# A change to a kernel

A Trainium2 kernel in raw Bass. Each change is traced through the code before it is run; then its result is given, and at the end why.

## The inputs

From the reference program:

~~~python
kernel_name = 'mk_adaln_ffn_d2_seqx_r8_9b0f8c'
~~~

The reference program's inputs, by name, type and shape:

~~~text
x: float32 [64, 32, 512]
cond_128: float32 [64, 128]
fside_S_0: float32 [32]
L0_cond_W0: float32 [128, 128]
L0_cond_b0: float32 [128]
L0_cond_W1: float32 [128, 128]
L0_cond_b1: float32 [128]
L0_cond_W2: float32 [128, 8]
L0_cond_b2: float32 [8]
L0_cond_weight: float32 [8, 32, 32, 1]
L0_cond_bias_k: float32 [8, 32]
L0_ffn_gate_w: int32 [512, 1792]
L0_ffn_gate_z: int32 [4, 1792]
L0_ffn_gate_s: float32 [4, 1792]
L0_ffn_up_w: int32 [512, 1792]
L0_ffn_up_z: int32 [4, 1792]
L0_ffn_up_s: float32 [4, 1792]
L0_ffn_down_w: int32 [1792, 512]
L0_ffn_down_z: int32 [14, 512]
L0_ffn_down_s: float32 [14, 512]
L1_cond_weight: float32 [32, 8, 9]
L1_cond_c_weight: float32 [32, 128]
L1_ffn_gate: float32 [8, 16]
L1_ffn_kernel: float32 [512, 512]
L1_ffn_bias: float32 [512]
L1_ffn_lora_A: float32 [16, 32, 512]
L1_ffn_lora_B: float32 [16, 512, 32]
L1_ffn_lora_A_shared: float32 [32, 512]
L1_ffn_lora_B_shared: float32 [512, 32]
~~~

## The kernel

This version passes the check below. Parts that the changes do not touch are left out, as marked.

~~~python
from contextlib import ExitStack
import concourse.bass as bass
from concourse import mybir
F32 = mybir.dt.float32
F32R = mybir.dt.float32r
I32 = mybir.dt.int32
ALU = mybir.AluOpType
ACT = mybir.ActivationFunctionType
AX = mybir.AxisListType
P = 128
B, S, H = 64, 32, 512
I = 1792
G = H // P
IT = I // P
TOK = 512
TB = B * S // TOK
BB = TOK // S
UNITS = TB * IT
PH = 4
C = H // P
KX = 8
NL, R = 16, 32
GB = 8
QB = 4
NQ = B // QB
BANKS = 8
LAG = 2
HBUF = LAG + 1
SLOTS = 4
AHEAD = 5
MIX_AT = 8
START = dict(w0=128, emb=B, b0=1, w1=128, b1=1, w2=KX, b2=KX, cw=128, fside=1)
CONV_W = 3 * P
KEEP = dict(ident=128, delta=32, wmix=2 * 32, gate=4 * GB, sgu=IT * 2 * G, sd=C * IT, bias=C, bk=32, sha=PH * R)
def spans(widths):
    at, out = 0, {}
    for name, w in widths.items():
        out[name] = (at, at + w)
        at += w
    return out, at
START_AT, START_W = spans(START)
KEEP_AT, KEEP_W = spans(KEEP)
def ring_order():
    out = []
    def add(engine, *tile):
        out.append((tile, engine))
    def codes(it):
        for kind in range(3):
            add("dve", "zero", it, kind)
    codes(0)
    add("act", "hid", 0)
    add("act", "hid", 1)
    add("act", "logit")
    add("dve", "ctx")
    add("dve", "att")
    add("act", "agg", 0)
    codes(1)
    for c in range(G):
        add("dve", "mix", 0, c)
    for it in range(2, AHEAD):
        add("act", "agg", it - 1)
        codes(it)
    for u in range(UNITS + LAG - 1):
        tb, it = divmod(u, IT)
        for g in range(G):
            prep = u + AHEAD < IT
            if u < UNITS:
                add("act" if g == 0 else "dve", "gate", u, g)
                if g == 2 and tb + 1 < TB and MIX_AT < it <= MIX_AT + G:
                    add("dve", "mix", tb + 1, it - MIX_AT - 1)
                if g == 1 and prep:
                    add("dve", "zero", u + AHEAD, 0)
                add("act" if g == 0 else "dve", "up", u, g)
                if g in (1, 2) and prep:
                    add("dve", "zero", u + AHEAD, g)
            if u >= LAG:
                add("act", "down", u - LAG, g)
    add("dve", "turn", 0)
    for q in range(NQ + 5):
        if q + 1 < NQ:
            add("dve", "turn", q + 1)
# ... lines 82 to 97 left out
def ffn_block_kernel(nc, start, keep, conv, codes, zeros, x_rows, x_phase, k_raw, lora_a, lora_b, shared_b, out):
    ring = ring_order()
    place = {tile: n for n, (tile, _) in enumerate(ring)}
    turns = {"act": 0, "dve": 0}
    freed_at = []
    for _, engine in ring:
        turns[engine] += 1
        freed_at.append((engine, turns[engine]))
    with ExitStack() as ctx:
        def sb(name, shape, dt=F32):
            return ctx.enter_context(nc.sbuf_tensor(name, shape, dt))
        def sem(name):
            return ctx.enter_context(nc.semaphore(name))
        psum = ctx.enter_context(nc.psum_tensor("psum", [P, BANKS, 512], F32))
# ... lines 112 to 114 left out
        hid = sb("hid", [P, HBUF, 2, TOK], F32R)
        resid = sb("resid", [P, B, PH, S])
        acc = sb("acc", [P, 2, 2, TOK])
        part = sb("part", [P, 3, TOK])
        blocks = sb("blocks", [P, BB // 4, P])
        load = sb("load", [P, 5120])
        agg = sb("agg", [P, TB * 4, S])
        abr = sb("abr", [64, TOK], F32R)
        convw = sb("convw", [P, 2, 3 * P], F32R)
        kc = sb("kc", [P, KEEP_W])
        onesr = sb("onesr", [64, P], F32R)
        identr = sb("identr", [3 * IT, 3 * IT], F32R)
        ones = sb("ones", [1, B])
        attrep = sb("attrep", [P, 2, B])
        att_t = sb("att_t", [KX, B])
        ctxb = sb("ctxb", [P, B])
        soft = sb("soft", [B, 4 + KX])
        def kept(name, rows=P):
            a, b = KEEP_AT[name]
            return kc[0:rows, a:b]
        wgu_v = wgu[:, :].rearrange("p (t k g i) -> p t k g i", t=IT, k=2, g=G)
        wd_v = wd[:, :].rearrange("p (t c m) -> p t c m", t=IT, c=C)
# ... lines 137 to 139 left out
        ident = kept("ident")
        acc_f = acc[:, :, :, :].rearrange("p a b t -> p (a b t)")
        def first(name, rows=P):
            a, b = START_AT[name]
            return acc_f[0:rows, a:b]
        att_wide = acc_f[0:B, 1024:1280]
        zeros_i = acc_f[0:3 * IT, 1280:1792].bitcast(I32)
        def abf(tb):
            return acc_f[0:KX, 1280:1792] if tb == 0 else load[0:KX, 4096:4608]
        hid_t = acc_f[:, 1792:1920].rearrange("p (n b) -> p n b", n=2)
        zeros_r = wgu_v[0:3 * IT, IT - 1, 1, :, :].rearrange("p g i -> p (g i)")
        stage = load[:, 0:2048].rearrange("p (s n) -> p s n", s=SLOTS)
        xrow = load[:, 2048:4096].rearrange("p (t h) -> p t h", t=4)
        chooser = load[:, 4096:5120].rearrange("p (k n) -> p k n", k=2)
        conv_f = acc_f[:, 512:512 + CONV_W]
        k_f = load[:, 0:2048]
        la_f = load[:, 2048:4096].rearrange("p (k n) -> p k n", k=4)
        lb_f = load[:, 0:2048].rearrange("p (k n) -> p k n", k=4)
# ... lines 158 to 167 left out
        start_in, keep_in, zeros_in, conv_in = sem("start_in"), sem("keep_in"), sem("zeros_in"), sem("conv_in")
        codes_in = [sem(f"codes_in{s}") for s in range(SLOTS)]
        rows_in = sem("rows_in")
        resid_in = [sem(f"resid_in{t}") for t in range(TB)]
        k_in, la_in, lb_in, shb_in = sem("k_in"), sem("la_in"), sem("lb_in"), sem("shb_in")
        stored = [sem(f"stored{i}") for i in range(3)]
        filled = sem("filled")
        freed = {"act": sem("freed_act"), "dve": sem("freed_dve")}
        memsets = sem("memsets")
        zeros_ready = sem("zeros_ready")
        warm = sem("warm")
        negmax_ready, exp_ready = sem("negmax_ready"), sem("exp_ready")
        dve_chain = sem("dve_chain")
        att_ready = sem("att_ready")
        chooser_ready = sem("chooser_ready")
        abf_ready = sem("abf_ready")
        ab_hi, ab_lo = sem("ab_hi"), sem("ab_lo")
        conv_hi, conv_lo = sem("conv_hi"), sem("conv_lo")
# ... lines 186 to 188 left out
        added = sem("added")
# ... lines 190 to 196 left out
        def bank(*tile):
            return psum[:, place[tile] % BANKS, :]
        def is_filled(eng, *tile):
            eng.wait_ge(filled, place[tile] + 1)
        def is_freed(eng, *tile):
            engine, count = freed_at[place[tile]]
            eng.wait_ge(freed[engine], count)
        def choose(eng, tb):
            if tb:
                is_filled(eng, "agg", tb - 1)
            for k in range(2):
                a = attrep[:, k, tb * BB:(tb + 1) * BB].unsqueeze(2).to_broadcast([P, BB, S])
                d = kept("delta").unsqueeze(1).to_broadcast([P, BB, S])
                last = eng.tensor_tensor(chooser[:, k, :].rearrange("p (b i) -> p b i", b=BB), a, d, ALU.mult)
            last.then_inc(chooser_ready, 1)
        block = ctx.enter_context(nc.Block())
        @block.sync
        def _(sp):
            def load_codes(it):
                for n in range(3 * it, 3 * it + 3):
                    if n >= SLOTS:
                        is_freed(sp, "zero", *divmod(n - SLOTS, 3))
                    sp.dma_start(stage[:, n % SLOTS, :].bitcast(I32), codes[n]).then_inc(codes_in[n % SLOTS], 16)
            def load_rows(tb):
                if tb:
                    sp.wait_ge(filled, place[("mix", tb - 1, G - 1)] + 1)
                sp.dma_start(xrow, x_rows[tb]).then_inc(rows_in, 16)
            sp.dma_start(acc_f[:, 0:START_W], start).then_inc(start_in, 16)
            load_codes(0)
            load_rows(0)
            load_codes(1)
            sp.dma_start(conv_f, conv).then_inc(conv_in, 16)
            for it in range(2, IT):
                load_codes(it)
                if it == 4:
                    sp.dma_start(resid[:, 0:BB, :, :], x_phase[:, 0:BB]).then_inc(resid_in[0], 16)
                if it == 9:
                    load_rows(1)
            for tb in range(1, TB):
                sp.dma_start(resid[:, tb * BB:(tb + 1) * BB, :, :],
                             x_phase[:, tb * BB:(tb + 1) * BB]).then_inc(resid_in[tb], 16)
            for tb in range(2, TB):
                load_rows(tb)
            sp.wait_ge(filled, place[("mix", TB - 1, G - 1)] + 1)
            sp.dma_start(k_f, k_raw).then_inc(k_in, 16)
            sp.dma_start(la_f, lora_a).then_inc(la_in, 16)
            sp.dma_start(shb_f, shared_b).then_inc(shb_in, 16)
            sp.wait_ge(k_lo, 1)
            sp.dma_start(lb_f, lora_b).then_inc(lb_in, 16)
            for n in range(TB * C):
                tb, c = divmod(n, C)
                is_freed(sp, "lin", tb, c)
                sp.dma_start(out[tb, c], staged[:, n % 3, :]).then_inc(stored[n % 3], 16)
            for s in range(3):
                sp.wait_ge(stored[s], 16 * len(range(s, TB * C, 3)))
        @block.tensor
        def _(pe):
            def claim(*tile):
                n = place[tile]
                if n >= BANKS:
                    engine, count = freed_at[n - BANKS]
                    pe.wait_ge(freed[engine], count)
                return psum[:, n % BANKS, :]
            def spread_zeros(it, kind):
                t = claim("zero", it, kind)
                r = kind * IT + it
                pe.matmul(t, identr[:, r:r + 1].to_broadcast([3 * IT, P]), zeros_r,
                          start=True, stop=True).then_inc(filled, 1)
            def aggregate(tb):
                t = claim("agg", tb)
                pe.wait_ge(chooser_ready, tb + 1)
                for n in range(4):
                    for k in range(2):
                        last = pe.matmul(t[:, n * S:(n + 1) * S], chooser[:, k, n * P:(n + 1) * P],
                                         kept("wmix").rearrange("p (k o) -> p k o", k=2)[:, k, :],
                                         start=(k == 0), stop=(k == 1))
                last.then_inc(filled, 1)
            def mix(tb, c):
                t = claim("mix", tb, c)
                if c == 0:
                    pe.wait_ge(rows_in, 16 * (tb + 1))
                    pe.wait_ge(ab_lo, tb + 1)
                    pe.wait_ge(blocks_ready, tb + 1)
                pe.matmul(t, onesr[:, :], abr[:, :], start=True, stop=False)
                for n in range(4):
                    last = pe.matmul(t[:, n * P:(n + 1) * P], xrow[:, n, c * P:(c + 1) * P],
                                     blocks[:, n, :], start=False, stop=(n == 3))
                last.then_inc(filled, 1)
            def project(u, kind, g):
                tb, it = divmod(u, IT)
                t = claim(("gate", "up")[kind], u, g)
                if it == 0 and kind == 0:
                    is_freed(pe, "mix", tb, g)
                if tb == 0 and g == 0:
                    is_freed(pe, "zero", it, kind)
                for half in range(2):
                    last = pe.matmul(t, wgu_v[:, it, kind, g, :], mixed_v[:, tb % 2, half, g, :],
                                     start=(half == 0), stop=(half == 1))
                last.then_inc(filled, 1)
            def down(u, c):
                it = u % IT
                t = claim("down", u, c)
                if c == 0:
                    pe.wait_ge(hid_lo, u + 1)
                    if u < IT:
                        is_freed(pe, "zero", it, 2)
                for half in range(2):
                    last = pe.matmul(t, wd_v[:, it, c, :], hid[:, u % HBUF, half, :],
                                     start=(half == 0), stop=(half == 1))
                last.then_inc(filled, 1)
            def turn(q):
                t = claim("turn", q)
                tb = q * QB // BB
                pe.wait_ge(added, (tb + 1) * IT * C)
                for j in range(QB):
                    last = pe.transpose(t[:, j * P:(j + 1) * P],
                                        resid[:, q * QB + j, :, :].rearrange("p k o -> p (k o)"), ident)
                last.then_inc(filled, 1)
            def convolve(q):
                t = claim("conv", q)
                if q == 0:
                    pe.wait_ge(conv_lo, 1)
                is_freed(pe, "turn", q)
                n = 0
                for j in range(3):
                    for w, x in ((0, 0), (0, 1), (1, 0)):
                        last = pe.matmul(t, convw[:, w, j * P:(j + 1) * P], cin[:, q % 2, x, :, j:j + P],
                                         start=(n == 0), stop=(n == 8))
                        n += 1
                last.then_inc(filled, 1)
            def turn_back(q):
                t = claim("back", q)
                is_freed(pe, "conv", q)
                for j in range(QB):
                    last = pe.transpose(t[:, j * P:(j + 1) * P], cout[:, q % 2, j, :], ident)
                last.then_inc(filled, 1)
            def gate_a(k):
                t = claim("lora_a", k)
                if k == 0:
                    pe.wait_ge(gsel_ready, 1)
                    pe.wait_ge(la_in, 16)
                for n in range(4):
                    last = pe.matmul(t[:, 0:GB * R], la_f[:, n, k * P:(k + 1) * P], gsel[:, n, :],
                                     start=(n == 0), stop=(n == 3))
                last.then_inc(filled, 1)
            def gate_b(half):
                t = claim("lora_b", half)
                if half == 0:
                    pe.wait_ge(lb_in, 16)
                for n in range(4):
                    last = pe.matmul(t, gsel[:, n, half * P:(half + 1) * P], lb_f[:, n, :],
                                     start=(n == 0), stop=(n == 3))
                last.then_inc(filled, 1)
            THREE = ((0, 0), (0, 1), (1, 0))
# ... lines 351 to 363 left out
            def linear(tb, c):
                t = claim("lin", tb, c)
                if tb == 0 and c == 0:
                    pe.wait_ge(k_lo, 1)
                    is_freed(pe, "lora_b", 1)
                    pe.wait_ge(sh_lo, 2)
                n = 0
                for k in range(PH):
                    for w, x in THREE:
                        pe.matmul(t, kr[:, w, k, c, :], lin_in[:, tb % 2, x, :, k, :],
                                  start=(n == 0), stop=False)
                        n += 1
                if c == 0:
                    is_freed(pe, "ax", tb)
                for n, (w, x) in enumerate(THREE):
                    last = pe.matmul(t, br[:, w, tb, c, :], axr[:, tb % 2, x, :], start=False, stop=(n == 2))
                last.then_inc(filled, 1)
            pe.wait_ge(zeros_ready, 1)
            for (kind, *at), _ in ring:
                if kind == "hid" and at[0] == 0:
                    pe.wait_ge(start_in, 16)
                    pe.matmul(claim("hid", 0)[:, 0:B], first("w0"), first("emb"),
                              start=True, stop=True).then_inc(filled, 1)
                elif kind == "hid":
                    is_freed(pe, "hid", 0)
                    pe.matmul(claim("hid", 1)[:, 0:B], first("w1"), hid_t[:, 0, :],
                              start=True, stop=True).then_inc(filled, 1)
                elif kind == "logit":
                    t = claim("logit")[0:B, 0:KX]
                    is_freed(pe, "hid", 1)
                    pe.wait_ge(memsets, 4)
                    pe.matmul(t, hid_t[:, 1, :], first("w2"), start=True, stop=False)
                    pe.matmul(t, ones[:, :], first("b2", 1), start=False, stop=True).then_inc(filled, 1)
                elif kind == "ctx":
                    pe.matmul(claim("ctx")[:, 0:B], first("cw"), first("emb"),
                              start=True, stop=True).then_inc(filled, 1)
                elif kind == "att":
# ... lines 401 to 405 left out
                    pe.transpose(t[0:KX, 2 * B:3 * B], att_wide[:, 0:KX * R:R], ident[0:B, 0:B])\
                      .then_inc(filled, 1)
                elif kind == "zero":
                    spread_zeros(*at)
                elif kind == "agg":
                    aggregate(*at)
                elif kind == "mix":
# ... lines 413 to 432 left out
                    linear(*at)
        @block.scalar
        def _(act):
            act.dma_start(kc[:, :], keep).then_inc(keep_in, 16)
            act.dma_start(zeros_i, zeros).then_inc(zeros_in, 16)
            act.wait_ge(memsets, 1)
            act.activation(soft[0:1, 0:1], ones[0:1, 0:1], ACT.Gelu).then_inc(warm, 1)
            act.wait_ge(start_in, 16)
            for n, b in enumerate(("b0", "b1")):
                is_filled(act, "hid", n)
                act.activation(hid_t[:, n, :], bank("hid", n)[:, 0:B], ACT.Gelu, bias=first(b))\
                   .then_inc(freed["act"], 1)
            act.wait_ge(warm, 1)
            act.activation(soft[0:1, 0:1], ones[0:1, 0:1], ACT.Exp).then_inc(warm, 1)
            act.wait_ge(negmax_ready, 1)
            act.activation(soft[:, 4:4 + KX], bank("logit")[0:B, 0:KX], ACT.Exp, bias=soft[:, 1:2],
                           accum_out=soft[:, 2:3]).then_inc(freed["act"], 1)
            def bias_hi(tb):
                act.wait_ge(abf_ready, tb + 1)
                act.wait_ge(memsets, 4)
                if tb:
                    act.wait_ge(filled, place[("mix", tb - 1, G - 1)] + 1)
                act.activation(abr[0:KX, :], abf(tb), ACT.Copy).then_inc(ab_hi, 1)
            def mixed_hi(tb, c):
                is_filled(act, "mix", tb, c)
                act.activation(mixed_v[:, tb % 2, 0, c, :], bank("mix", tb, c), ACT.Copy).then_inc(mix_hi, 1)
            def silu(u):
                is_freed(act, "gate", u, G - 1)
                g = acc[:, u % 2, 0, :]
                act.activation(g, g, ACT.Silu).then_inc(silu_done, 1)
            def first_group(u, kind):
                name = ("gate", "up")[kind]
                is_filled(act, name, u, 0)
                if u >= 2:
                    act.wait_ge(hid_lo, u - 1)
                act.activation(acc[:, u % 2, kind, :], bank(name, u, 0), ACT.Copy,
                               scale=sgu[:, u % IT, kind, 0:1]).then_inc(freed["act"], 1)
            def product_hi(u):
                act.wait_ge(prod_done, u + 1)
                act.activation(hid[:, u % HBUF, 0, :], acc[:, u % 2, 1, :], ACT.Copy).then_inc(hid_hi, 1)
            def scale_down(u, c):
                n = u * C + c
                is_filled(act, "down", u, c)
                if n >= 3:
                    act.wait_ge(added, n - 2)
                act.activation(part[:, n % 3, :], bank("down", u, c), ACT.Copy,
                               scale=sd[:, c, u % IT:u % IT + 1]).then_inc(freed["act"], 1)
            def keep_blocks(tb):
                is_filled(act, "agg", tb)
                act.activation(agg[:, 4 * tb:4 * tb + 4, :],
                               bank("agg", tb)[:, 0:4 * S].rearrange("p (n o) -> p n o", n=4), ACT.Copy)\
                   .then_inc(freed["act"], 1)
            def place_blocks(tb):
                is_freed(act, "agg", tb)
                if tb:
                    act.wait_ge(filled, place[("mix", tb - 1, G - 1)] + 1)
                for j in range(4):
                    r = slice(S * j, S * j + S)
                    last = act.activation(blocks[r, :, r], agg[r, 4 * tb:4 * tb + 4, :], ACT.Copy)
                last.then_inc(blocks_ready, 1)
            bias_hi(0)
            keep_blocks(0)
            place_blocks(0)
            for c in range(G):
                mixed_hi(0, c)
            act.wait_ge(conv_in, 16)
            act.activation(convw[:, 0, :], conv_f, ACT.Copy).then_inc(conv_hi, 1)
            for tb in range(1, TB):
                keep_blocks(tb)
            for u in range(UNITS + 1):
                tb, it = divmod(u, IT)
                if u < UNITS:
# ... lines 505 to 508 left out
                    first_group(u, 1)
                if u >= LAG:
                    scale_down(u - LAG, 0)
                if 1 <= u <= UNITS:
                    product_hi(u - 1)
                if tb + 1 < TB and MIX_AT < it <= MIX_AT + G:
                    mixed_hi(tb + 1, it - MIX_AT - 1)
                for c in range(1, C):
                    if u >= LAG:
                        scale_down(u - LAG, c)
                if tb + 1 < TB and it == MIX_AT:
                    place_blocks(tb + 1)
                if tb + 1 < TB and it == MIX_AT - 2:
                    bias_hi(tb + 1)
            def turned_hi(q):
                is_filled(act, "turn", q)
                if q == 0:
                    act.wait_ge(pads, 1)
                act.activation(cin[:, q % 2, 0, :, 1:1 + P],
                               bank("turn", q).rearrange("p (b m) -> p b m", b=QB), ACT.Copy)\
                   .then_inc(turn_hi, 1)
            def back_in_hi(q):
                is_filled(act, "back", q)
                act.activation(lin_in[:, (q // 4) % 2, 0, (q % 4) * QB:(q % 4 + 1) * QB, :, :],
                               bank("back", q).rearrange("p (b k o) -> p b k o", b=QB, k=PH), ACT.Copy)\
                   .then_inc(back_hi, 1)
# ... lines 535 to 575 left out
        def _(pool):
            pool.memset(ones[:, :], 1.0).then_inc(memsets, 1)
            pool.memset(onesr[:, :].bitcast(F32), 1.0).then_inc(memsets, 1)
            pool.memset(abr[:, :].bitcast(F32), 0.0).then_inc(memsets, 1)
            pool.memset(blocks[:, :, :], 0.0).then_inc(memsets, 1)
            is_freed(pool, "att")
            pool.wait_ge(keep_in, 16)
            for tb in range(1, TB):
                choose(pool, tb)
            for u in range(UNITS):
                tb = u // IT
                if u % IT == 0:
                    pool.wait_ge(resid_in[tb], 16)
                for c in range(C):
                    n = u * C + c
                    is_freed(pool, "down", u, c)
                    if n >= C:
                        pool.wait_ge(added, n - C + 1)
                    r = resid[:, tb * BB:(tb + 1) * BB, c, :]
                    pool.tensor_tensor(r, r, part[:, n % 3, :].rearrange("p (b o) -> p b o", b=BB),
                                       ALU.add).then_inc(added, 1)
            pool.wait_ge(added, UNITS * C)
            pool.memset(axr[0:32, :, :, 256:512].bitcast(F32), 0.0).then_inc(ax_pads, 1)
            pool.wait_ge(ax_pads, 1)
            pool.memset(axr[32:64, :, :, 0:256].bitcast(F32), 0.0).then_inc(ax_pads, 1)
        @block.vector
        def _(dve):
            steps = [0]
            def chain(ins):
                steps[0] += 1
                ins.then_inc(dve_chain, 1)
                dve.wait_ge(dve_chain, steps[0])
            def split_codes(it, kind):
                is_filled(dve, "zero", it, kind)
                n = 3 * it + kind
                dve.wait_ge(codes_in[n % SLOTS], 16 * (n // SLOTS + 1))
                if it == IT - 1 and kind == 1:
                    is_filled(dve, "zero", IT - 1, 2)
                dst = wgu_v[:, it, kind, :, :] if kind < 2 else wd_v[:, it, :, :]
                dve.tensor_tensor(dst.rearrange("p a b -> p (a b)"),
                                  stage[:, n % SLOTS, :].bitcast(I32),
                                  bank("zero", it, kind), ALU.subtract).then_inc(freed["dve"], 1)
            def bias(tb):
                if tb == 1:
                    is_filled(dve, "agg", TB - 1)
                if tb:
                    dve.wait_ge(ab_lo, tb)
                a = att_t[:, tb * BB:(tb + 1) * BB].unsqueeze(2).to_broadcast([KX, BB, S])
                b = kept("bk", KX).unsqueeze(1).to_broadcast([KX, BB, S])
                dve.tensor_tensor(abf(tb).rearrange("k (b o) -> k b o", b=BB), a, b, ALU.mult)\
                   .then_inc(abf_ready, 1)
            def bias_lo(tb):
                dve.wait_ge(ab_hi, tb + 1)
                dve.tensor_tensor(abr[32:32 + KX, :], abf(tb), abr[0:KX, :], ALU.subtract)\
                   .then_inc(ab_lo, 1)
            def mixed_lo(tb, c):
                dve.wait_ge(mix_hi, tb * G + c + 1)
                dve.tensor_tensor(mixed_v[:, tb % 2, 1, c, :], bank("mix", tb, c),
                                  mixed_v[:, tb % 2, 0, c, :], ALU.subtract).then_inc(freed["dve"], 1)
            def add_group(u, kind, g):
                name = ("gate", "up")[kind]
                is_filled(dve, name, u, g)
                is_freed(dve, name, u, g - 1)
                a = acc[:, u % 2, kind, :]
                dve.scalar_tensor_tensor(a, bank(name, u, g), sgu[:, u % IT, kind, g:g + 1], a,
                                         ALU.mult, ALU.add).then_inc(freed["dve"], 1)
            def product(u):
                dve.wait_ge(silu_done, u + 1)
                is_freed(dve, "up", u, G - 1)
                dve.tensor_tensor(acc[:, u % 2, 1, :], acc[:, u % 2, 0, :], acc[:, u % 2, 1, :],
                                  ALU.mult).then_inc(prod_done, 1)
            def product_lo(u):
                dve.wait_ge(hid_hi, u + 1)
                dve.tensor_tensor(hid[:, u % HBUF, 1, :], acc[:, u % 2, 1, :], hid[:, u % HBUF, 0, :],
                                  ALU.subtract).then_inc(hid_lo, 1)
            dve.wait_ge(zeros_in, 16)
            dve.tensor_copy(zeros_r, zeros_i)
            dve.wait_ge(keep_in, 16)
            dve.tensor_copy(identr[:, :], ident[0:3 * IT, 0:3 * IT]).then_inc(zeros_ready, 1)
            for kind in range(3):
                split_codes(0, kind)
            is_filled(dve, "logit")
            dve.wait_ge(warm, 2)
            chain(dve.reduce_max(soft[:, 0:1], bank("logit")[0:B, 0:KX], AX.X))
            dve.tensor_scalar(soft[:, 1:2], soft[:, 0:1], -1.0, None, ALU.mult).then_inc(negmax_ready, 1)
            is_filled(dve, "ctx")
            dve.tensor_scalar(ctxb[:, :], bank("ctx")[:, 0:B], first("fside"), None, ALU.add)\
               .then_inc(freed["dve"], 1)
            is_freed(dve, "logit")
            chain(dve.reciprocal(soft[:, 3:4], soft[:, 2:3]))
            dve.tensor_scalar(att_wide.rearrange("b (k i) -> b k i", k=KX),
                              soft[:, 4:4 + KX].unsqueeze(2).to_broadcast([B, KX, R]), soft[:, 3:4], None,
                              ALU.mult).then_inc(att_ready, 1)
            is_filled(dve, "att")
            dve.tensor_copy(attrep[:, :, :].rearrange("p k b -> p (k b)"), bank("att")[:, 0:2 * B])
            dve.tensor_copy(att_t[:, :], bank("att")[0:KX, 2 * B:3 * B]).then_inc(freed["dve"], 1)
            is_freed(dve, "att")
            choose(dve, 0)
            bias(0)
            dve.wait_ge(memsets, 4)
            bias_lo(0)
            for kind in range(3):
                split_codes(1, kind)
            for c in range(G):
                mixed_lo(0, c)
            dve.wait_ge(conv_hi, 1)
            dve.tensor_tensor(convw[:, 1, :], conv_f, convw[:, 0, :], ALU.subtract).then_inc(conv_lo, 1)
            for it in range(2, AHEAD):
                for kind in range(3):
                    split_codes(it, kind)
            for u in range(UNITS + 1):
                tb, it = divmod(u, IT)
                prep = u + AHEAD < IT
# ... lines 689 to 702 left out
                    mixed_lo(tb + 1, it - MIX_AT - 1)
                if u < UNITS:
                    add_group(u, 1, 2)
                    if prep:
                        split_codes(u + AHEAD, 2)
                    add_group(u, 0, 3)
                    add_group(u, 1, 3)
                if tb + 1 < TB and it == MIX_AT - 2:
                    bias(tb + 1)
                if tb + 1 < TB and it == MIX_AT - 1:
                    bias_lo(tb + 1)
                if u == UNITS - 1:
                    dve.memset(cin[:, :, :, :, 0:130:129].rearrange("p s h b e -> p (s h b) e").bitcast(F32),
                               0.0).then_inc(pads, 1)
# ... lines 717 to 798 left out
def lay_out(d):
    import numpy as np
    def padded(a, rows=P):
        a = a.reshape(a.shape[0], -1)
        return np.concatenate([a, np.zeros((rows - a.shape[0], a.shape[1]), a.dtype)]) if a.shape[0] < rows else a
    def phase_cols(a):
        return a.reshape(*a.shape[:-1], P, C).swapaxes(-1, -2)
# ... lines 806 to 816 left out
    start = dict(
        w0=d["L0_cond_W0"], w1=d["L0_cond_W1"], w2=d["L0_cond_W2"], emb=d["cond_128"].T,
        cw=np.tile(d["L1_cond_c_weight"].T, (1, PH)), b0=d["L0_cond_b0"][:, None], b1=d["L0_cond_b1"][:, None],
        fside=np.tile(d["fside_S_0"], PH)[:, None], b2=d["L0_cond_b2"][None, :])
    sgu = np.stack([d["L0_ffn_gate_s"], d["L0_ffn_up_s"]])
    keep = dict(
        ident=np.eye(P, dtype=np.float32), delta=np.tile(np.eye(S, dtype=np.float32), (P // S, 1)),
        wmix=d["L0_cond_weight"][..., 0].reshape(2, 4, S, S).transpose(1, 3, 0, 2),
        gate=np.repeat(d["L1_ffn_gate"].T.reshape(4, 4, 1, GB), R, axis=2).transpose(1, 2, 0, 3).reshape(P, 4 * GB),
        sgu=sgu.reshape(2, G, IT, P).transpose(3, 2, 0, 1),
        sd=phase_cols(d["L0_ffn_down_s"]).transpose(2, 1, 0),
        bias=d["L1_ffn_bias"].reshape(P, C), bk=d["L0_cond_bias_k"],
# ... lines 829 to 832 left out
    codes = np.concatenate([guw, dw], axis=2).reshape(IT, P, 3, 512).transpose(0, 2, 1, 3).reshape(3 * IT, P, 512)
# ... lines 834 to 841 left out
        keep=np.concatenate([padded(keep[n]) for n in KEEP], axis=1),
# ... lines 843 to 846 left out
def kernel(**inputs):
# ... lines 848 to 852 left out
    args = [nc.dram_tensor(n, a.shape, mybir.dt.from_np(a.dtype), kind="ExternalInput").ap()
            for n, a in arrays.items()]
    out = nc.dram_tensor("out", (TB, C, P, TOK), F32, kind="ExternalOutput").ap()
# ... lines 856 to 860 left out
~~~

## The check

Each version is built for the chip and then run in the instruction-level simulator with its race detector on. The run must end, and the outputs must be finite and agree with the reference within bounds. A version can fail by a data race, a semaphore race, a deadlock, NaN or inf, wrong values, a read of memory that it has not written, or a refusal by the build. The simulator fills memory that was never written with NaN and refuses most reads of bytes that still belong to an earlier tile.

## Change 1, to the kernel above

~~~diff
--- before.py
+++ after.py
@@ -28,6 +28,7 @@
 HBUF = LAG + 1
 SLOTS = 4
 AHEAD = 5
+AGG_AT = (0, 2, 4)
 MIX_AT = 8
 START = dict(w0=128, emb=B, b0=1, w1=128, b1=1, w2=KX, b2=KX, cw=128, fside=1)
 CONV_W = 3 * P
@@ -44,22 +45,25 @@
     out = []
     def add(engine, *tile):
         out.append((tile, engine))
-    def codes(it):
-        for kind in range(3):
-            add("dve", "zero", it, kind)
-    codes(0)
+    def zero(it, kind):
+        add("act" if kind == 2 else "dve", "zero", it, kind)
+    start_codes = [(it, kind) for it in range(AHEAD) for kind in range(3)]
+    def codes(n):
+        for _ in range(min(n, len(start_codes))):
+            zero(*start_codes.pop(0))
     add("act", "hid", 0)
     add("act", "hid", 1)
     add("act", "logit")
     add("dve", "ctx")
+    codes(2)
     add("dve", "att")
+    codes(4)
     add("act", "agg", 0)
-    codes(1)
+    codes(3)
     for c in range(G):
         add("dve", "mix", 0, c)
-    for it in range(2, AHEAD):
-        add("act", "agg", it - 1)
-        codes(it)
+        codes(1)
+    codes(3 * AHEAD)
     for u in range(UNITS + LAG - 1):
         tb, it = divmod(u, IT)
         for g in range(G):
@@ -69,12 +73,14 @@
                 if g == 2 and tb + 1 < TB and MIX_AT < it <= MIX_AT + G:
                     add("dve", "mix", tb + 1, it - MIX_AT - 1)
                 if g == 1 and prep:
-                    add("dve", "zero", u + AHEAD, 0)
+                    zero(u + AHEAD, 0)
                 add("act" if g == 0 else "dve", "up", u, g)
                 if g in (1, 2) and prep:
-                    add("dve", "zero", u + AHEAD, g)
+                    zero(u + AHEAD, g)
             if u >= LAG:
                 add("act", "down", u - LAG, g)
+            if g == 0 and u in AGG_AT:
+                add("act", "agg", AGG_AT.index(u) + 1)
     add("dve", "turn", 0)
     for q in range(NQ + 5):
         if q + 1 < NQ:
@@ -123,12 +129,13 @@
         convw = sb("convw", [P, 2, 3 * P], F32R)
         kc = sb("kc", [P, KEEP_W])
         onesr = sb("onesr", [64, P], F32R)
-        identr = sb("identr", [3 * IT, 3 * IT], F32R)
+        identr = sb("identr", [P, P], F32R)
         ones = sb("ones", [1, B])
         attrep = sb("attrep", [P, 2, B])
         att_t = sb("att_t", [KX, B])
         ctxb = sb("ctxb", [P, B])
         soft = sb("soft", [B, 4 + KX])
+        silu_warm = sb("silu_warm", [1, 1])
         def kept(name, rows=P):
             a, b = KEEP_AT[name]
             return kc[0:rows, a:b]
@@ -151,7 +158,7 @@
         stage = load[:, 0:2048].rearrange("p (s n) -> p s n", s=SLOTS)
         xrow = load[:, 2048:4096].rearrange("p (t h) -> p t h", t=4)
         chooser = load[:, 4096:5120].rearrange("p (k n) -> p k n", k=2)
-        conv_f = acc_f[:, 512:512 + CONV_W]
+        conv_f = agg[:, 4:16, :].rearrange("p n o -> p (n o)")
         k_f = load[:, 0:2048]
         la_f = load[:, 2048:4096].rearrange("p (k n) -> p k n", k=4)
         lb_f = load[:, 0:2048].rearrange("p (k n) -> p k n", k=4)
@@ -175,6 +182,7 @@
         freed = {"act": sem("freed_act"), "dve": sem("freed_dve")}
         memsets = sem("memsets")
         zeros_ready = sem("zeros_ready")
+        down_float = sem("down_float")
         warm = sem("warm")
         negmax_ready, exp_ready = sem("negmax_ready"), sem("exp_ready")
         dve_chain = sem("dve_chain")
@@ -209,19 +217,37 @@
                 d = kept("delta").unsqueeze(1).to_broadcast([P, BB, S])
                 last = eng.tensor_tensor(chooser[:, k, :].rearrange("p (b i) -> p b i", b=BB), a, d, ALU.mult)
             last.then_inc(chooser_ready, 1)
+        def bias(eng, tb):
+            if tb == 1:
+                is_filled(eng, "agg", TB - 1)
+            if tb > 1:
+                eng.wait_ge(ab_lo, tb)
+            a = att_t[:, tb * BB:(tb + 1) * BB].unsqueeze(2).to_broadcast([KX, BB, S])
+            b = kept("bk", KX).unsqueeze(1).to_broadcast([KX, BB, S])
+            eng.tensor_tensor(abf(tb).rearrange("k (b o) -> k b o", b=BB), a, b, ALU.mult)\
+               .then_inc(abf_ready, 1)
+        def bias_lo(eng, tb):
+            eng.wait_ge(ab_hi, tb + 1)
+            eng.tensor_tensor(abr[32:32 + KX, :], abf(tb), abr[0:KX, :], ALU.subtract)\
+               .then_inc(ab_lo, 1)
         block = ctx.enter_context(nc.Block())
         @block.sync
         def _(sp):
             def load_codes(it):
                 for n in range(3 * it, 3 * it + 3):
                     if n >= SLOTS:
-                        is_freed(sp, "zero", *divmod(n - SLOTS, 3))
+                        last_it, last_kind = divmod(n - SLOTS, 3)
+                        if last_kind == 2:
+                            sp.wait_ge(down_float, last_it + 1)
+                        else:
+                            is_freed(sp, "zero", last_it, last_kind)
                     sp.dma_start(stage[:, n % SLOTS, :].bitcast(I32), codes[n]).then_inc(codes_in[n % SLOTS], 16)
             def load_rows(tb):
                 if tb:
                     sp.wait_ge(filled, place[("mix", tb - 1, G - 1)] + 1)
                 sp.dma_start(xrow, x_rows[tb]).then_inc(rows_in, 16)
             sp.dma_start(acc_f[:, 0:START_W], start).then_inc(start_in, 16)
+            sp.dma_start(kc[:, :], keep).then_inc(keep_in, 16)
             load_codes(0)
             load_rows(0)
             load_codes(1)
@@ -259,9 +285,13 @@
                 return psum[:, n % BANKS, :]
             def spread_zeros(it, kind):
                 t = claim("zero", it, kind)
+                if kind == 2:
+                    pe.wait_ge(down_float, it + 1)
+                    pe.matmul(t, identr[:, :], wd_v[:, it, :, :].rearrange("p a b -> p (a b)"),
+                              start=True, stop=False)
                 r = kind * IT + it
-                pe.matmul(t, identr[:, r:r + 1].to_broadcast([3 * IT, P]), zeros_r,
-                          start=True, stop=True).then_inc(filled, 1)
+                pe.matmul(t, identr[0:3 * IT, r:r + 1].to_broadcast([3 * IT, P]), zeros_r,
+                          start=(kind < 2), stop=True).then_inc(filled, 1)
             def aggregate(tb):
                 t = claim("agg", tb)
                 pe.wait_ge(chooser_ready, tb + 1)
@@ -274,6 +304,8 @@
             def mix(tb, c):
                 t = claim("mix", tb, c)
                 if c == 0:
+                    if tb == 0:
+                        pe.wait_ge(memsets, 4)
                     pe.wait_ge(rows_in, 16 * (tb + 1))
                     pe.wait_ge(ab_lo, tb + 1)
                     pe.wait_ge(blocks_ready, tb + 1)
@@ -378,7 +410,6 @@
                 for n, (w, x) in enumerate(THREE):
                     last = pe.matmul(t, br[:, w, tb, c, :], axr[:, tb % 2, x, :], start=False, stop=(n == 2))
                 last.then_inc(filled, 1)
-            pe.wait_ge(zeros_ready, 1)
             for (kind, *at), _ in ring:
                 if kind == "hid" and at[0] == 0:
                     pe.wait_ge(start_in, 16)
@@ -391,7 +422,7 @@
                 elif kind == "logit":
                     t = claim("logit")[0:B, 0:KX]
                     is_freed(pe, "hid", 1)
-                    pe.wait_ge(memsets, 4)
+                    pe.wait_ge(memsets, 1)
                     pe.matmul(t, hid_t[:, 1, :], first("w2"), start=True, stop=False)
                     pe.matmul(t, ones[:, :], first("b2", 1), start=False, stop=True).then_inc(filled, 1)
                 elif kind == "ctx":
@@ -406,6 +437,8 @@
                     pe.transpose(t[0:KX, 2 * B:3 * B], att_wide[:, 0:KX * R:R], ident[0:B, 0:B])\
                       .then_inc(filled, 1)
                 elif kind == "zero":
+                    if at == [0, 0]:
+                        pe.wait_ge(zeros_ready, 1)
                     spread_zeros(*at)
                 elif kind == "agg":
                     aggregate(*at)
@@ -433,20 +466,10 @@
                     linear(*at)
         @block.scalar
         def _(act):
-            act.dma_start(kc[:, :], keep).then_inc(keep_in, 16)
             act.dma_start(zeros_i, zeros).then_inc(zeros_in, 16)
             act.wait_ge(memsets, 1)
-            act.activation(soft[0:1, 0:1], ones[0:1, 0:1], ACT.Gelu).then_inc(warm, 1)
+            act.activation(soft[0:1, 3:4], ones[0:1, 0:1], ACT.Gelu).then_inc(warm, 1)
             act.wait_ge(start_in, 16)
-            for n, b in enumerate(("b0", "b1")):
-                is_filled(act, "hid", n)
-                act.activation(hid_t[:, n, :], bank("hid", n)[:, 0:B], ACT.Gelu, bias=first(b))\
-                   .then_inc(freed["act"], 1)
-            act.wait_ge(warm, 1)
-            act.activation(soft[0:1, 0:1], ones[0:1, 0:1], ACT.Exp).then_inc(warm, 1)
-            act.wait_ge(negmax_ready, 1)
-            act.activation(soft[:, 4:4 + KX], bank("logit")[0:B, 0:KX], ACT.Exp, bias=soft[:, 1:2],
-                           accum_out=soft[:, 2:3]).then_inc(freed["act"], 1)
             def bias_hi(tb):
                 act.wait_ge(abf_ready, tb + 1)
                 act.wait_ge(memsets, 4)
@@ -477,8 +500,19 @@
                     act.wait_ge(added, n - 2)
                 act.activation(part[:, n % 3, :], bank("down", u, c), ACT.Copy,
                                scale=sd[:, c, u % IT:u % IT + 1]).then_inc(freed["act"], 1)
+            def down_to_float(it):
+                n = 3 * it + 2
+                act.wait_ge(codes_in[n % SLOTS], 16 * (n // SLOTS + 1))
+                act.activation(wd_v[:, it, :, :].rearrange("p a b -> p (a b)"),
+                               stage[:, n % SLOTS, :].bitcast(I32), ACT.Copy).then_inc(down_float, 1)
+            def keep_down(it):
+                is_filled(act, "zero", it, 2)
+                act.activation(wd_v[:, it, :, :].rearrange("p a b -> p (a b)"), bank("zero", it, 2),
+                               ACT.Copy).then_inc(freed["act"], 1)
             def keep_blocks(tb):
                 is_filled(act, "agg", tb)
+                if tb == 1:
+                    act.wait_ge(conv_lo, 1)
                 act.activation(agg[:, 4 * tb:4 * tb + 4, :],
                                bank("agg", tb)[:, 0:4 * S].rearrange("p (n o) -> p n o", n=4), ACT.Copy)\
                    .then_inc(freed["act"], 1)
@@ -490,15 +524,31 @@
                     r = slice(S * j, S * j + S)
                     last = act.activation(blocks[r, :, r], agg[r, 4 * tb:4 * tb + 4, :], ACT.Copy)
                 last.then_inc(blocks_ready, 1)
-            bias_hi(0)
-            keep_blocks(0)
-            place_blocks(0)
-            for c in range(G):
-                mixed_hi(0, c)
+            for (kind, *at), _ in ring[:place["gate", 0, 0]]:
+                if kind == "hid":
+                    is_filled(act, "hid", at[0])
+                    act.activation(hid_t[:, at[0], :], bank("hid", at[0])[:, 0:B], ACT.Gelu,
+                                   bias=first(("b0", "b1")[at[0]])).then_inc(freed["act"], 1)
+                elif kind == "logit":
+                    act.wait_ge(warm, 1)
+                    act.activation(soft[0:1, 3:4], ones[0:1, 0:1], ACT.Exp).then_inc(warm, 1)
+                    act.wait_ge(negmax_ready, 1)
+                    act.activation(soft[:, 4:4 + KX], bank("logit")[0:B, 0:KX], ACT.Exp, bias=soft[:, 1:2],
+                                   accum_out=soft[:, 2:3]).then_inc(freed["act"], 1)
+                    act.activation(silu_warm[:, :], ones[0:1, 0:1], ACT.Silu)
+                elif kind == "zero" and at[1] == 1:
+                    down_to_float(at[0])
+                elif kind == "zero" and at[1] == 2:
+                    keep_down(at[0])
+                elif kind == "att":
+                    bias_hi(0)
+                elif kind == "agg":
+                    keep_blocks(0)
+                    place_blocks(0)
+                elif kind == "mix":
+                    mixed_hi(0, at[1])
             act.wait_ge(conv_in, 16)
             act.activation(convw[:, 0, :], conv_f, ACT.Copy).then_inc(conv_hi, 1)
-            for tb in range(1, TB):
-                keep_blocks(tb)
             for u in range(UNITS + 1):
                 tb, it = divmod(u, IT)
                 if u < UNITS:
@@ -509,16 +559,22 @@
                     first_group(u, 1)
                 if u >= LAG:
                     scale_down(u - LAG, 0)
+                if u + AHEAD < IT:
+                    down_to_float(u + AHEAD)
                 if 1 <= u <= UNITS:
                     product_hi(u - 1)
+                if u in AGG_AT:
+                    keep_blocks(AGG_AT.index(u) + 1)
                 if tb + 1 < TB and MIX_AT < it <= MIX_AT + G:
                     mixed_hi(tb + 1, it - MIX_AT - 1)
                 for c in range(1, C):
+                    if c == 2 and u + AHEAD < IT:
+                        keep_down(u + AHEAD)
                     if u >= LAG:
                         scale_down(u - LAG, c)
                 if tb + 1 < TB and it == MIX_AT:
                     place_blocks(tb + 1)
-                if tb + 1 < TB and it == MIX_AT - 2:
+                if tb + 1 < TB and it == MIX_AT - 1:
                     bias_hi(tb + 1)
             def turned_hi(q):
                 is_filled(act, "turn", q)
@@ -580,19 +636,30 @@
             pool.memset(blocks[:, :, :], 0.0).then_inc(memsets, 1)
             is_freed(pool, "att")
             pool.wait_ge(keep_in, 16)
-            for tb in range(1, TB):
-                choose(pool, tb)
-            for u in range(UNITS):
-                tb = u // IT
-                if u % IT == 0:
-                    pool.wait_ge(resid_in[tb], 16)
-                for c in range(C):
-                    n = u * C + c
+            for (kind, *at), _ in ring:
+                if kind == "agg" and at[0] + 1 < TB:
+                    choose(pool, at[0] + 1)
+                elif kind == "gate" and at[1] == 0:
+                    tb, it = divmod(at[0], IT)
+                    if tb + 1 < TB and it == MIX_AT - 2:
+                        pool.wait_ge(added, (at[0] - LAG) * C)
+                        bias(pool, tb + 1)
+                        pool.wait_ge(abf_ready, tb + 2)
+                    if tb + 1 < TB and it == MIX_AT:
+                        pool.wait_ge(added, (at[0] - LAG) * C)
+                        bias_lo(pool, tb + 1)
+                        pool.wait_ge(ab_lo, tb + 2)
+                elif kind == "down":
+                    u, c = at
+                    tb = u // IT
+                    if u % IT == 0 and c == 0:
+                        pool.wait_ge(resid_in[tb], 16)
                     is_freed(pool, "down", u, c)
-                    if n >= C:
-                        pool.wait_ge(added, n - C + 1)
+                    if u:
+                        pool.wait_ge(added, (u - 1) * C + c + 1)
+                    slot = (u * C + c) % 3
                     r = resid[:, tb * BB:(tb + 1) * BB, c, :]
-                    pool.tensor_tensor(r, r, part[:, n % 3, :].rearrange("p (b o) -> p b o", b=BB),
+                    pool.tensor_tensor(r, r, part[:, slot, :].rearrange("p (b o) -> p b o", b=BB),
                                        ALU.add).then_inc(added, 1)
             pool.wait_ge(added, UNITS * C)
             pool.memset(axr[0:32, :, :, 256:512].bitcast(F32), 0.0).then_inc(ax_pads, 1)
@@ -611,23 +678,9 @@
                 dve.wait_ge(codes_in[n % SLOTS], 16 * (n // SLOTS + 1))
                 if it == IT - 1 and kind == 1:
                     is_filled(dve, "zero", IT - 1, 2)
-                dst = wgu_v[:, it, kind, :, :] if kind < 2 else wd_v[:, it, :, :]
-                dve.tensor_tensor(dst.rearrange("p a b -> p (a b)"),
+                dve.tensor_tensor(wgu_v[:, it, kind, :, :].rearrange("p a b -> p (a b)"),
                                   stage[:, n % SLOTS, :].bitcast(I32),
-                                  bank("zero", it, kind), ALU.subtract).then_inc(freed["dve"], 1)
-            def bias(tb):
-                if tb == 1:
-                    is_filled(dve, "agg", TB - 1)
-                if tb:
-                    dve.wait_ge(ab_lo, tb)
-                a = att_t[:, tb * BB:(tb + 1) * BB].unsqueeze(2).to_broadcast([KX, BB, S])
-                b = kept("bk", KX).unsqueeze(1).to_broadcast([KX, BB, S])
-                dve.tensor_tensor(abf(tb).rearrange("k (b o) -> k b o", b=BB), a, b, ALU.mult)\
-                   .then_inc(abf_ready, 1)
-            def bias_lo(tb):
-                dve.wait_ge(ab_hi, tb + 1)
-                dve.tensor_tensor(abr[32:32 + KX, :], abf(tb), abr[0:KX, :], ALU.subtract)\
-                   .then_inc(ab_lo, 1)
+                                  bank("zero", it, kind), ALU.add).then_inc(freed["dve"], 1)
             def mixed_lo(tb, c):
                 dve.wait_ge(mix_hi, tb * G + c + 1)
                 dve.tensor_tensor(mixed_v[:, tb % 2, 1, c, :], bank("mix", tb, c),
@@ -649,40 +702,39 @@
                 dve.tensor_tensor(hid[:, u % HBUF, 1, :], acc[:, u % 2, 1, :], hid[:, u % HBUF, 0, :],
                                   ALU.subtract).then_inc(hid_lo, 1)
             dve.wait_ge(zeros_in, 16)
-            dve.tensor_copy(zeros_r, zeros_i)
+            dve.tensor_scalar(zeros_r, zeros_i, -1.0, None, ALU.mult)
             dve.wait_ge(keep_in, 16)
-            dve.tensor_copy(identr[:, :], ident[0:3 * IT, 0:3 * IT]).then_inc(zeros_ready, 1)
-            for kind in range(3):
-                split_codes(0, kind)
-            is_filled(dve, "logit")
-            dve.wait_ge(warm, 2)
-            chain(dve.reduce_max(soft[:, 0:1], bank("logit")[0:B, 0:KX], AX.X))
-            dve.tensor_scalar(soft[:, 1:2], soft[:, 0:1], -1.0, None, ALU.mult).then_inc(negmax_ready, 1)
-            is_filled(dve, "ctx")
-            dve.tensor_scalar(ctxb[:, :], bank("ctx")[:, 0:B], first("fside"), None, ALU.add)\
-               .then_inc(freed["dve"], 1)
-            is_freed(dve, "logit")
-            chain(dve.reciprocal(soft[:, 3:4], soft[:, 2:3]))
-            dve.tensor_scalar(att_wide.rearrange("b (k i) -> b k i", k=KX),
-                              soft[:, 4:4 + KX].unsqueeze(2).to_broadcast([B, KX, R]), soft[:, 3:4], None,
-                              ALU.mult).then_inc(att_ready, 1)
-            is_filled(dve, "att")
-            dve.tensor_copy(attrep[:, :, :].rearrange("p k b -> p (k b)"), bank("att")[:, 0:2 * B])
-            dve.tensor_copy(att_t[:, :], bank("att")[0:KX, 2 * B:3 * B]).then_inc(freed["dve"], 1)
-            is_freed(dve, "att")
-            choose(dve, 0)
-            bias(0)
-            dve.wait_ge(memsets, 4)
-            bias_lo(0)
-            for kind in range(3):
-                split_codes(1, kind)
-            for c in range(G):
-                mixed_lo(0, c)
+            dve.tensor_copy(identr[:, :], ident).then_inc(zeros_ready, 1)
+            for (kind, *at), _ in ring[:place["gate", 0, 0]]:
+                if kind == "zero" and at[1] < 2:
+                    split_codes(*at)
+                elif kind == "logit":
+                    is_filled(dve, "logit")
+                    chain(dve.reduce_max(soft[:, 0:1], bank("logit")[0:B, 0:KX], AX.X))
+                    dve.tensor_scalar(soft[:, 1:2], soft[:, 0:1], -1.0, None, ALU.mult).then_inc(negmax_ready, 1)
+                elif kind == "ctx":
+                    is_filled(dve, "ctx")
+                    dve.tensor_scalar(ctxb[:, :], bank("ctx")[:, 0:B], first("fside"), None, ALU.add)\
+                       .then_inc(freed["dve"], 1)
+                elif kind == "att":
+                    is_freed(dve, "logit")
+                    chain(dve.reciprocal(soft[:, 3:4], soft[:, 2:3]))
+                    dve.tensor_scalar(att_wide.rearrange("b (k i) -> b k i", k=KX),
+                                      soft[:, 4:4 + KX].unsqueeze(2).to_broadcast([B, KX, R]), soft[:, 3:4],
+                                      None, ALU.mult).then_inc(att_ready, 1)
+                    is_filled(dve, "att")
+                    dve.tensor_copy(attrep[:, :, :].rearrange("p k b -> p (k b)"), bank("att")[:, 0:2 * B])
+                    dve.tensor_copy(att_t[:, :], bank("att")[0:KX, 2 * B:3 * B]).then_inc(freed["dve"], 1)
+                    is_freed(dve, "att")
+                    choose(dve, 0)
+                    bias(dve, 0)
+                elif kind == "agg":
+                    dve.wait_ge(memsets, 3)
+                    bias_lo(dve, 0)
+                elif kind == "mix":
+                    mixed_lo(0, at[1])
             dve.wait_ge(conv_hi, 1)
             dve.tensor_tensor(convw[:, 1, :], conv_f, convw[:, 0, :], ALU.subtract).then_inc(conv_lo, 1)
-            for it in range(2, AHEAD):
-                for kind in range(3):
-                    split_codes(it, kind)
             for u in range(UNITS + 1):
                 tb, it = divmod(u, IT)
                 prep = u + AHEAD < IT
@@ -703,14 +755,8 @@
                     mixed_lo(tb + 1, it - MIX_AT - 1)
                 if u < UNITS:
                     add_group(u, 1, 2)
-                    if prep:
-                        split_codes(u + AHEAD, 2)
                     add_group(u, 0, 3)
                     add_group(u, 1, 3)
-                if tb + 1 < TB and it == MIX_AT - 2:
-                    bias(tb + 1)
-                if tb + 1 < TB and it == MIX_AT - 1:
-                    bias_lo(tb + 1)
                 if u == UNITS - 1:
                     dve.memset(cin[:, :, :, :, 0:130:129].rearrange("p s h b e -> p (s h b) e").bitcast(F32),
                                0.0).then_inc(pads, 1)
~~~

### Trace

1. Hunks in order.
- Ring: `zero` kind 2 is freed by "act"; start codes interleave with att, agg 0 and mix; agg 1..3 move to u = 0, 2, 4 through `AGG_AT`.
- Buffers: `identr` [128,128], new `silu_warm`, `conv_f` moves into `agg[:, 4:16]`; new semaphore `down_float`.
- `bias` and `bias_lo` take an engine. sp releases kind-2 stages on `down_float` and loads `keep`.
- PE: kind 2 becomes two accumulating matmuls; the memsets and zeros_ready waits move.
- act: walks the ring; `down_to_float`, `keep_down`; warm column 0 becomes 3; bias_hi moves to it = 7.
- pool: walks the ring and takes bias(1..3) and bias_lo(1..3). dve: walks the ring, negates zeros, adds.

2. Space. TB = 4, BB = 16. Counting wgu 57344, wd 28672, mixed 32768 (sizes taken from their views, definitions left out), hid 12288, resid 32768, acc 8192, part 6144, blocks 2048, load 20480, agg 2048, abr 2048, convw 3072, kc 524·4 = 2096, onesr 512, identr 512, ones 256, attrep 512, att_t 256, ctxb 256, soft 48 and silu_warm 4 gives 212324 bytes. 224 KiB less 16 KiB of scratch, as the Trainium skill's SBUF page gives, is 212992. Rounding the small tensors to 32 bytes gives 212384. It fits by about 600 bytes, provided lines 158-167 hold only views.

3. Start ring indices: hid 0,1; logit 2; ctx 3; z00 4; z01 5; att 6; z02 7; z10 8; z11 9; z12 10; agg0 11; z20..z22 12-14; mix0 15; z30 16; mix1 17; z31 18; mix2 19; z32 20; mix3 21; z40..z42 22-24; gate00 25. Do the engines free in this order? act frees hid, hid, logit, z02, z12, agg0, z22, z32, z42. dve frees ctx, z00, z01, att, z10, z11, z20, z21, mix0, z30, and so on. Both loops iterate over that same ring, so `freed_at` counts match.

4. Start-up deadlock? z02 needs `down_float` 1, which act raises at z01, before `bias_hi(0)`. bias_hi(0) needs abf_ready 1; dve gives it in the att branch, whose PE transpose precedes z02. dve's bias_lo(0) at agg needs ab_hi 1, already issued by act. mix0 claims z02's bank, freed by keep_down(0), and act reaches place_blocks(0) before z22 and mix0. No cycle remains.

5. Stage slots. n = 5 needs n = 1, freed by split(0,1); n = 6 needs n = 2, `down_float` 1; n = 8 needs z11; n = 14 needs z31. In the loop at u, down_to_float(u+5) reads n = 3(u+5)+2; its slot waits for zero(u+4,1), split by dve at u−1. At u = 8, n = 41 waits for n = 37 = zero(12,1), done at u = 7. Each reader raises the release that lets the slot's next DMA start, so the `codes_in` counts stay unambiguous.

6. Loop freeing order on act per u: ring gives gate0, up0, down0, agg, down1, zero kind 2, down2, down3. Code gives first_group twice, scale_down 0, keep_blocks, c = 1, then `if c == 2 and u + AHEAD < IT: keep_down`, then c = 2, 3. These agree; first_group of kind 0 lies in left-out lines 505-508.

7. Last code at u = 8: split(13,1) waits for zero(13,2), because it overwrites `zeros_r`. Can PE get there while dve stands? Let zero(13,2) be i: i−8 is down(6,0), i−9 is up(8,0), i−10 is gate(8,0), i−11 is down(5,3), all freed by act. `down_float` 14 comes from act after scale_down(6,0) and before product_hi(7). scale_down(6,0) needs added 22, from downs ahead of pool's gate(8,0). No circle forms.

8. Kind-2 arithmetic and access. act writes float codes to wd_v and raises down_float; PE multiplies by the identity with start=True, stop=False, then adds negated zeros with start=False into the same bank and columns. Both span 128 output partitions and 512 columns, so accumulation is sound. keep_down waits for `filled`, raised on the second matmul; MATMULs complete in program order on the TensorE page, so wd_v is no longer being read. For kinds 0 and 1, code + (−zero) matches the old difference.

9. `conv_f` in agg columns 4..15 is 12·32 = 384 = CONV_W. keep_blocks(0) uses 0..3. keep_blocks(1) waits conv_lo, raised after dve's read and after conv_hi. Closed, including for tb = 2, 3, which follow on act.

10. Moved waits. logit needs only `ones`, memset 1; mix at tb 0 waits memsets 4; blocks and abr are covered by act's bias_hi wait at 4, and dve's 3 covers abr. PE waits zeros_ready at z00, ahead of att's use of ident. The removed warm 2 wait protected soft column 0; warm now writes column 3, and reciprocal waits for the logit free, which follows the warm on act's FIFO.

11. Pool chain. choose(1) at agg 0, choose(2) at u = 0, choose(3) at u = 2 after down(0,0), which act frees before keep_blocks(2). At gate(6,0): added 16 equals the downs of units 0..3, exactly those ahead in the ring; bias(1) overwrites the chooser only after agg 3 (u = 4) is filled. act's bias_hi(1) ends u = 7; pool's bias_lo(1) at gate(8,0) waits added 24, units 0..5, again exact. mix(1,0) at u = 9 then sees ab_lo 2. act at u = 8 needs at most added 25, after bias_lo, whose ab_hi was raised at u = 7.

12. Shared counters: ab_lo is raised by dve, then pool. Pool's rise follows ab_hi 2, which follows mix(0) filled, which follows PE's wait for ab_lo 1. abf_ready is likewise separated by agg 3. No wait can be met by a wrong increment.

13. Operand legality: pool touches only SBUF. `abr[32:32 + KX, :]` from inputs at partition 0 crosses quadrants on the output only. The GPSIMD page says each core works on its native 16 partitions; whether an output may start elsewhere the Trainium skill does not say outright. This stays a residual risk. Both inputs start at partition 0.

14. Name `bias` now lives in the kernel scope; a clash with left-out lines cannot be judged. End reuse: sp overwrites stage after mix(3,3) is filled, and PE had already waited on `down_float` 14 and on the zero frees.

15. Weighing: no printed line gives a race, cycle or wrong value. The riskiest new access is conv data inside agg, closed by `act.wait_ge(conv_lo, 1)`; the residual doubts are pool's shifted output and the narrow space. The forecast is a pass.

Verdict before the run: it passes the check (chance of passing: 77 in 100).

### Result

The version passed the check.

## Why change 1 passed

A near version failed with a data race:

~~~text
RaceCondition: Serialization hazard (Pool instruction with Q7 core 2 writing SBUF partitions 32-47 then Pool instruction with Q7 core 0 writing SBUF partitions 32-47): the earlier instruction is Pool instruction #40 and engine Pool is only synchronized with Pool instructions through #37 when the current instruction issues; two Q7 cores both reading, or both writing, the same 16 SBUF partitions at the same time can corrupt data and hang the Pool engine (seen on trn2 hardware). Make the Pool engine wait for the earlier instruction's completion before it issues the current one.
Earlier instruction:
[cut]
~~~

From that version to this one:

~~~diff
--- before.py
+++ after.py
@@ -643,7 +643,11 @@
                     tb, it = divmod(at[0], IT)
                     if tb + 1 < TB and it == MIX_AT - 2:
+                        pool.wait_ge(added, (at[0] - LAG) * C)
                         bias(pool, tb + 1)
+                        pool.wait_ge(abf_ready, tb + 2)
                     if tb + 1 < TB and it == MIX_AT:
+                        pool.wait_ge(added, (at[0] - LAG) * C)
                         bias_lo(pool, tb + 1)
+                        pool.wait_ge(ab_lo, tb + 2)
                 elif kind == "down":
                     u, c = at
~~~

The riskiest place is `bias_lo`, moved from dve to Pool. Its output `abr[32:32 + KX, :]` starts at partition 32, so Pool's core 0 writes there. The neighbouring adds on `resid` start at partition 0, so their core 2 writes partitions 32-47. The tensors differ, but the message's rule concerns partitions: two cores must not both write the same 16 at once. Pool's queue order alone does not prevent it; the Trainium skill's GPSIMD page says consecutive Pool instructions are no barrier between cores.

Without the added lines, `bias_lo(pool, 1)` follows the unit-5 adds. The last waits on `is_freed(pool, "down", 5, 3)`; act's `scale_down` for n = 23 had waited for `added` 21. That leaves the last three of 24 adds unordered. "through #37" with #40 as the earlier instruction fits that gap, so the pair is likely add (5,3) and `bias_lo`.

In this version `pool.wait_ge(added, (at[0] - LAG) * C)` at unit 8 waits for 24, all adds issued. `pool.wait_ge(ab_lo, tb + 2)` then holds the next add, whose core 2 would meet `bias_lo`'s core 0. That second wait, and both around `bias`, are not isolated by the one message; removing each alone is not run. `bias` itself starts at partition 0.

On a chip. No chip run of this version is shown, and a pass in the simulator leaves that open.

The trace in hindsight. The forecast was right, but its reasons close the real risk only partly. Step 11 counted `added` 24 as "units 0..5, again exact", which is the fact that orders the adds before `bias_lo`, yet used it only for progress. Step 13 saw the shifted output and left it "a residual risk"; it never joined the two or named `pool.wait_ge(ab_lo, tb + 2)`. The result settles step 13's doubt about legality in the simulator, and step 2's about fit.

Step 2 is false in "kc 524·4 = 2096": `sha` is PH·R = 128 wide, so KEEP_W is 588 and kc takes 2352 bytes. The total becomes 212580, rounded 212640, leaving about 200 bytes of about 212,800, not "about 600".

Steps 2, 6 and 14 touched left-out lines.

To carry over. When a Pool instruction whose output starts at a shifted partition is placed among Pool instructions starting at partition 0, check for a completion wait on both sides of it, even if the tensors are different.
